# A change to a kernel

A Trainium2 kernel in raw Bass. Each change is traced through the code before it is run; then its result is given, and at the end why.

## The inputs

From the reference program:

~~~python
kernel_name = 'mk_sandwich_d2_jaxref_r8_55eb37'
~~~

The reference program's inputs, by name, type and shape:

~~~text
L0_attn_x: float32 [2, 1024, 256]
L0_attn_wq: float32 [256, 256]
L0_attn_wk: float32 [256, 64]
L0_attn_wv: float32 [256, 64]
L0_attn_wo: float32 [256, 256]
L0_ffn_W_fc: float32 [1024, 256]
L0_ffn_W_proj: float32 [256, 1024]
L1_attn_W_in: float32 [256, 1216]
L1_attn_W_out: float32 [512, 256]
L1_attn_dt_bias: float32 [64]
L1_attn_A_log: float32 [64]
L1_attn_D_param: float32 [64]
L1_attn_B_bias: float32 [64, 64]
L1_attn_C_bias: float32 [64, 64]
L1_attn_rope_freqs: float32 [64, 32]
L1_attn_norm_w: float32 [512]
L1_ffn_factors: float32 [8, 256, 256]
L1_ffn_bias: float32 [256]
~~~

## The kernel

This version passes the check below. Parts that the changes do not touch are left out, as marked.

~~~python
from contextlib import ExitStack
import numpy as np
import concourse.bass as bass
from concourse import mybir
F32 = mybir.dt.float32
BF16 = mybir.dt.bfloat16
I32 = mybir.dt.int32
ALU = mybir.AluOpType
ACT = mybir.ActivationFunctionType
AX = mybir.AxisListType.X
P = 128
BLOCKS = 4
ARENA = 39168
C = 256
KC = C // P
EPS_LN = 1e-5
H0, G0, D0, WIN = 16, 4, 16, 32
HPG = H0 // G0
SPLIT = 6 * D0
NEG = -1e30
QX_BANKS = ((0, 1, 2), (3, 6, 7))
MAX_BANKS = (0, 1, 5)
EPS_FF = float(np.finfo(np.float32).eps)
HID, GROUP = 1024, 64
HK = HID // P
HEADS, HD, NS = 64, 8, 64
DI = HEADS * HD
ROT = NS // 2
EPS_SS = 1e-6
Q = 64
PAIRS = HEADS // 2
ROUND = 1.5 * 2.0 ** 23
RANK = 8
def attention_plan(NT):
    def pieces(i):
        n = i + 1
        if n <= 4:
            nh = 4 // n
            return [(h, nh, 0, n) for h in range(0, H0, nh)]
        nh = 4 // (n - 4)
        return [p for h in range(0, H0, nh) for p in [(q, 1, 0, 4) for q in range(h, h + nh)] + [(h, nh, 4, n - 4)]]
# ... lines 42 to 68 left out
class Arena:
    def __init__(self, region):
        self.region, self.used = region, 0
    def take(self, *shape, dt=F32, parts=P):
        n = int(np.prod(shape))
        words = n if dt == F32 else (n + 1) // 2
        flat = self.region[0:parts, self.used:self.used + words]
        self.used += words
        if dt != F32:
            flat = flat.bitcast(dt)
        assert self.used <= self.region.shape[1], self.used
        if len(shape) == 1:
            return flat
        names = "abcdef"[:len(shape)]
        return flat.rearrange(f"p ({' '.join(names)}) -> p {' '.join(names)}", **dict(zip(names, shape)))
def build(nc, x, wq, wk, wv, wo, w_fc, w_proj, w_in, w_out, dt_bias, a_log, d_param, b_bias, c_bias, freqs, norm_w,
          factors, bias, ident_d, cos_d, sin_d, masks_d, reset_d, pick_d, spread_d, steps_d, heads_d, out):
    NB, T, _ = x.shape
    NT = T // P
# ... lines 88 to 91 left out
    with ctx:
        def sb(name, shape, dt=F32):
            return ctx.enter_context(nc.sbuf_tensor(name, shape, dt))
        def sem(name):
            return ctx.enter_context(nc.semaphore(name))
        PS = ctx.enter_context(nc.psum_tensor("PS", [P, 8, 512], F32))
        def psb(bank, n=1):
            return PS[:, bank, :].bitcast(BF16)
# ... lines 100 to 118 left out
        X = sb("X", [P, NT, C])
        S = sb("S", [P, NT, C])
        XN = S
        XT = sb("XT", [P, KC, T])
# ... lines 123 to 132 left out
        region = sb("region", [P, ARENA])
        sbl = sb
        arena = Arena(region)
        def sb(name, shape, dt=F32):
            return arena.take(*shape[1:], dt=dt, parts=shape[0])
        QT = sb("QT", [SPLIT + 3, H0, T], BF16)
        KT = sb("KT", [SPLIT + 3, G0, T], BF16)
        V = sb("V", [P, NT, G0, 32])
        VW = sb("VW", [P, NT, G0, 32])
        QK = sb("QK", [P, 2, 20, D0])
        RA = sb("RA", [P, 20, D0])
        RB = sb("RB", [P, 20, D0])
# ... lines 145 to 147 left out
        QX = sb("QX", [P, 2, 20, 6, D0], BF16)
        MB = sb("MB", [P, H0, 2])
        NM = sb("NM", [P, H0])
        NR = sb("NR", [P, H0])
        MX = sb("MX", [P, 3, H0], BF16)
        MS = sb("MS", [3 * H0, P], BF16)
        ML = sb("ML", [P, H0])
        PL = sb("PL", [P, H0 * WIN])
        PLE = sb("PLE", [P, H0 * WIN])
        PLT = sb("PLT", [P, H0 * WIN])
        PB = sb("PB", [P, 2 * G0, 512])
        OG = sb("OG", [P, 512])
        OL2 = sb("OL2", [P, 2, 512])
        RG = sb("RG", [P, 2, H0])
        AG = sb("AG", [P, C])
        AL = sb("AL", [P, C])
        AG2 = sb("AG2", [P, C])
        ATT = sb("ATT", [P, KC, P])
        attention_used = arena.used
        arena = Arena(region)
        hT = arena.take(HK, T)
        HQ = arena.take(HK, 512)
        RL = arena.take(2, 512)
        YF = arena.take(KC, 512)
        w1T = arena.take(KC, HID)
        w2T = arena.take(HK, C)
        w1T_d = nc.dram_tensor("w1T_scratch", (P, KC * HID), F32, kind="Internal").ap()
        w2T_d = nc.dram_tensor("w2T_scratch", (P, HK * C), F32, kind="Internal").ap()
        arena = Arena(region)
        fac = arena.take(KC, RANK, C)
        onesc = sbl("onesc", [P, 1])
        touch = sbl("touch", [P, 1])
        roundc = sbl("roundc", [P, 1])
        gs = sbl("gs", [P, NT])
        TW = arena.take(2, 2048)
        TWB = arena.take(2, 2048, dt=BF16)
        TR = arena.take(2, 2048, dt=BF16)
        TA = arena.take(2, 2048)
        TG = arena.take(2, 32)
        TGB = arena.take(2, 32, dt=BF16)
        TH = arena.take(2, 2, 32)
        bb = arena.take(2, 2, NS, parts=PAIRS)
        fr = arena.take(2, ROT, parts=PAIRS)
        ex = arena.take(4, 2, 2, ROT, parts=PAIRS)
        FR = arena.take(2, ROT, parts=PAIRS)
        FP = arena.take(3, 2, ROT, dt=BF16, parts=PAIRS)
        alog = arena.take(1)
        masks_f = arena.take(2 * P + H0 * WIN)
        arena.used = max(arena.used, attention_used)
        TWT = arena.take(2, 2048)
        steps_f = TWT[0:112, 0, 0:T]
        heads_f = TWT[:, 1, 0:4 * P]
        FE = arena.take(3, 8, P, dt=BF16, parts=PAIRS)
        ones_b = arena.take(T, dt=BF16)
        setup_used = arena.used
        arena = Arena(region)
        XS = arena.take(NT, DI)
        XV = arena.take(4, T)
        DT8 = arena.take(NT, HEADS)
        DTW = arena.take(NT, HEADS)
        ELT = arena.take(NT, HEADS)
        CD = arena.take(PAIRS, T // Q)
        MV = arena.take(PAIRS // 4, T, dt=BF16)
        shared = arena.used
        BCD = arena.take(NT, 3 * NS)
        BSQ = arena.take(NT, 2 * NS)
        DTA = arena.take(NT, HEADS)
        DTE = arena.take(NT, HEADS)
        WT = arena.take(NT, HEADS)
        BD = arena.take(NT, 4, P)
        DT = arena.take(NT, 2, HEADS)
        CUM = arena.take(T)
        LH = arena.take(T)
        LRES = arena.take(T)
        LP = arena.take(3, T, dt=BF16)
        ELH = arena.take(T)
        WH = arena.take(T)
        LCH = arena.take(PAIRS, T // Q)
        RST = arena.take(T)
        prep_used = arena.used
        arena.used = shared
        ZB = arena.take(T)
        T1 = arena.take(2, T)
        T2 = arena.take(2, T)
        PB1 = arena.take(2, T)
        PB2 = arena.take(T)
        PC1 = arena.take(2, T)
        PC2 = arena.take(T)
        BT = arena.take(2, NT, P)
        DD = arena.take(2, T)
        SS = arena.take(2, 16, 16)
        YT = arena.take(NT, 4, HD)
        YC = arena.take(2, 512)
        MT = S[:].rearrange("p t c -> p (t c)").rearrange("p (r t) -> p r t", r=2)
        arena.used = max(arena.used, setup_used, prep_used)
        DEC = arena.take(2, 16, 16)
        UI = arena.take(4, 2, 2, HD, NT)
        US = arena.take(2, NT, 2, 2, HD, 2)
        NL = arena.take(HEADS, Q, dt=BF16)
        steps = arena.take(T, dt=BF16)
        FZ = arena.take(PAIRS, P, dt=BF16)
        heads = arena.take(4, P, dt=BF16)
        arena.used = shared
        SZ = arena.take(2, DI)
        GT = arena.take(2, DI // P, P)
        GQ = arena.take(DI)
        parts_d = nc.dram_tensor("parts_scratch", (P, 4, T), BF16, kind="Internal").ap()
        turns_d = nc.dram_tensor("turns_scratch", (PAIRS, 3, 8, P), BF16, kind="Internal").ap()
        s_w = sem("weights_loaded")
        s_wt = sem("ff_weights_staged")
        s_wb = sem("bf16_identity_ready")
# ... lines 259 to 332 left out
        s_tkc = sem("decays_by_token_ready")
        s_lps = sem("parts_stored")
        s_fe = sem("turn_rates_ready")
        s_fes = sem("turn_rates_stored")
        s_fz = sem("turn_weights_loaded")
        s_fzz = sem("turn_weights_zeroed")
        s_kw = sem("loop_constants_loaded")
        s_kc = sem("loop_constants_ready")
        s_nl = sem("decay_weights_loaded")
        s_mv0 = sem("first_rows_loaded")
        s_mv = sem("rows_loaded")
        s_prep = sem("token_factors_ready")
        s_zm = sem("phases_ready")
        s_tr = sem("turns_rounded")
        s_zw = sem("turns_reduced")
        s_t1 = sem("sines_ready")
        s_t2 = [sem("swapped_loaded_0"), sem("swapped_loaded_1")]
        s_pm = sem("products_ready")
        s_bb = sem("rotated_b_ready")
        s_bc = sem("rotated_ready")
        s_tb = sem("b_transposed")
        s_g = sem("gram_ready")
        s_btc = sem("b_t_copied")
        s_u = sem("inputs_ready")
# ... lines 357 to 374 left out
        NLOAD = 22
        NCONST = 2
        LAST = PAIRS // 4 - 1
        def at(b, n, back=0):
            return b * PAIRS + (max(n - back, -1) + 1 if isinstance(n, int) else n - back + 1)
        @block.sync
        def _(sp):
# ... lines 382 to 400 left out
            ):
                sp.dma_start(dst, src, allow_slow_non_contiguous=True).then_inc(s_w, 16)
            sp.wait_ge(s_fe, 1)
            sp.dma_start(turns_d, FE).then_inc(s_fes, 16)
# ... lines 405 to 410 left out
            for k in range(4):
                for q in range(3):
                    r = 32 * q + 8 * k
                    sp.dma_start(FZ[r:r + 8].rearrange("r (i k) c -> r k i c", k=4)[:, k], rates[k, q]).then_inc(s_fz, 16)
            sp.dma_start(parts_d[:, 3, :], ones_b).then_inc(s_fz, 16)
            with sp.Fori(0, NB) as b:
                sp.wait_ge(s_out, b * 16)
                sp.dma_start(X[:], x[bass.ds(b, 1), :, :].rearrange("o (t p) c -> p (o t) c", p=P)).then_inc(s_x, 16)
                for i in range(NT):
                    sp.wait_ge(s_ms, b * NT + i + 1)
# ... lines 421 to 431 left out
                sp.wait_ge(s_lps, (b + 1) * 16)
                sp.wait_ge(s_fz, 13 * 16)
                cum = parts_d[0:HEADS].rearrange("(i q) a t -> (q a) i t", q=8)
                low = parts_d[HEADS:].rearrange("(i q) a t -> (q a) i t", q=8)
                for lo, hi, done in ((0, 1, s_mv0), (1, PAIRS // 4, s_mv)):
                    for q in range(3):
                        sp.dma_start(MV[32 * q:32 * q + 32, lo:hi], cum[:, lo:hi]).then_inc(done, 16)
                    sp.dma_start(MV[96:128, lo:hi], low[:, lo:hi]).then_inc(done, 16)
                    if lo == 0:
                        for a in range(3):
                            sp.dma_start(NL[64 + 16 * a:80 + 16 * a], parts_d[HEADS:, a].rearrange("h (k s) -> k h s", s=Q)
                                         ).then_inc(s_nl, 16)
                def swap(n, k):
                    sp.wait_ge(s_t1, at(b, n))
                    for q in range(4):
                        sp.dma_start(T2[32 * q:32 * q + 32, k % 2, :],
                                     T1[32 * (q ^ 1):32 * (q ^ 1) + 32, k % 2, :]).then_inc(s_t2[k % 2], 16)
                swap(0, 0)
                swap(1, 1)
                def slots(it, last):
                    for k in range(4):
                        if not (last and k >= 2):
                            swap(it * 4 + k + 2, k)
                slots(0, False)
                with sp.Fori(1, LAST) as it:
                    slots(it, False)
                slots(LAST, True)
                sp.wait_ge(s_res, b + 1)
                sp.dma_start(out[bass.ds(b, 1), :, :].rearrange("o (t p) c -> p (o t) c", p=P), X[:]).then_inc(s_out, 16)
            sp.wait_ge(s_out, 16 * NB)
        @block.gpsimd
        def _(pool):
            for z in (UI, US, DEC):
                nc.gpsimd.memset(z, 0.0)
                pool.drain()
            pool.drain().then_inc(s_zero, 1)
            nc.gpsimd.memset(FZ, 0.0)
            nc.gpsimd.memset(FE, 0.0)
            pool.drain()
            for j in range(2):
                nc.gpsimd.memset(FE[:, 0, 4 * j + 3, 64 * j:64 * j + ROT], 0.25)
            nc.gpsimd.memset(ones_b, 1.0)
            pool.drain().then_inc(s_fzz, 1)
            nc.gpsimd.memset(rate[0:64], 1.0)
            nc.gpsimd.memset(roundc[:], ROUND)
            nc.gpsimd.memset(onesc[:], 1.0).then_inc(s_zero, 1)
            pool.wait_ge(s_w, 16 * NLOAD)
            for w in range(2):
                v = bb[:, w].rearrange("r h (i two) -> r h i two", two=2)
                for half in range(2):
                    nc.gpsimd.tensor_copy(ex[:, 2 * w, :, half, :], v[:, :, :, 0])
                nc.gpsimd.tensor_scalar(ex[:, 2 * w + 1, :, 0, :], v[:, :, :, 1], -1.0, None, ALU.mult)
                nc.gpsimd.tensor_copy(ex[:, 2 * w + 1, :, 1, :], v[:, :, :, 1])
            pool.drain().then_inc(s_ex, 1)
            nc.gpsimd.tensor_scalar(FR, fr, 1.0 / (2.0 * np.pi), None, ALU.mult)
            pool.drain()
            for q in range(3):
                nc.gpsimd.tensor_copy(FP[:, q], FR)
                pool.drain()
                if q < 2:
                    nc.gpsimd.tensor_tensor(FR, FR, FP[:, q], ALU.subtract)
                    pool.drain()
                for j in range(2):
                    for half in range(2):
                        nc.gpsimd.tensor_copy(FE[:, q, 4 * j:4 * j + 3, 64 * j + 32 * half:64 * j + 32 * half + ROT],
                                              FP[:, q, j].unsqueeze(1).to_broadcast([PAIRS, 3, ROT]))
            pool.drain().then_inc(s_fe, 1)
            pool.wait_ge(s_wb, 1)
            nc.gpsimd.tensor_copy(NL[0:64], identb[0:64, 0:64].unsqueeze(1).to_broadcast([64, HEADS, Q]))
            pool.drain().then_inc(s_fzz, 1)
            pool.wait_ge(s_wtp, 8)
            pool.wait_ge(s_fs, 1)
            pool.wait_ge(s_rp, 1)
            with pool.Fori(0, NB) as b:
                pool.wait_ge(s_out, b * 16)
                nc.gpsimd.tensor_tensor(touch[:], onesc[:], onesc[:], ALU.mult)
                pool.drain()
                nc.gpsimd.memset(KT[SPLIT:SPLIT + 3, :, :], 1.0)
                pool.drain()
                for vt in (V, VW):
                    nc.gpsimd.memset(vt[:, :, :, D0 + 1:], 0.0)
                    pool.drain()
                    nc.gpsimd.memset(vt[:, :, :, D0:D0 + 1], 1.0)
                    pool.drain()
                pool.drain().then_inc(s_one, 1)
                for i in range(NT):
                    r = i % 2
                    pool.wait_ge(s_spl, b * NT + i + 1)
                    pool.wait_ge(s_qxt, b * NT + max(i - 1, 0))
                    nc.gpsimd.tensor_tensor(touch[:], onesc[:], onesc[:], ALU.mult)
                    kx = QX[:, r, H0:20]
                    for dst, part in (
                        (kx[:, :, 0:1, :], SP1), (kx[:, :, 3:4, :], SP1), (kx[:, :, 5:6, :], SP1),
                        (kx[:, :, 1:2, :], SP2), (kx[:, :, 4:5, :], SP2), (kx[:, :, 2:3, :], SP3),
                    ):
                        src = part[:, r, H0:20, :].unsqueeze(2)
                        last = nc.gpsimd.tensor_copy(dst, src)
                    pool.drain().then_inc(s_qx, 1)
                for half in range(2):
                    for k in range(1, HK):
                        pool.wait_ge(s_hq, b * 16 + half * HK + k + 1)
                        nc.gpsimd.tensor_tensor(HQ[:, 0], HQ[:, 0], HQ[:, k], ALU.add)
                        pool.drain()
                    pool.drain().then_inc(s_hs, 1)
                def slots(it):
                    for k in range(4):
                        n, r = it * 4 + k, k % 2
                        pool.wait_ge(s_pm, at(b, n))
                        nc.gpsimd.tensor_tensor(PB1[:, r], PB1[:, r], PB2, ALU.add).then_inc(s_bb, 1)
                        nc.gpsimd.tensor_tensor(PC1[:, r], PC1[:, r], PC2, ALU.add).then_inc(s_bc, 1)
                slots(0)
                with pool.Fori(1, LAST) as it:
                    slots(it)
                slots(LAST)
        @block.scalar
        def _(act):
            def transposed_input(b, block):
                for i in range(NT):
                    act.wait_ge(s_xtp, b * BLOCKS * NT + block * NT + i + 1)
                    nc.scalar.copy(XT[:, :, i * P:(i + 1) * P],
                                   PS[:, 6 + i % 2, 0:KC * P].rearrange("p (k t) -> p k t", k=KC)).then_inc(s_xt, 1)
# ... lines 553 to 570 left out
            with act.Fori(0, NB) as b:
# ... lines 572 to 603 left out
                for step in plan:
# ... lines 605 to 621 left out
                    elif kind == "flush":
                        act.wait_ge(s_pv, b * nunits + sum(s[0] == "score" and s[1] <= i for s in plan))
                        act.wait_ge(s_ot, b * NT + i)
                        nc.scalar.copy(OG[:], PS[:, 4, :]).then_inc(s_og, 1)
# ... lines 626 to 660 left out
                act.drain()
                nc.scalar.activation(DTE, DTE, ACT.Exp, scale=-1.0)
                act.drain()
                nc.scalar.activation(DTE, DTE, ACT.Ln, bias=1.0).then_inc(s_lg, 1)
                act.wait_ge(s_lh, b + 1)
                nc.scalar.activation(ELH[64:128], LH[64:128], ACT.Exp)
                nc.scalar.activation(WH[64:128], WH[64:128], ACT.Exp).then_inc(s_eh, 1)
                act.wait_ge(s_tk, b + 1)
                nc.scalar.copy(ELT, PS[:, 1, :].rearrange("p (t h) -> p t h", t=NT))
                nc.scalar.activation(CD, PS[:, 3, :].rearrange("p (r k) -> p r k", r=PAIRS), ACT.Exp)
                nc.scalar.copy(WT, PS[:, 2, :].rearrange("p (t h) -> p t h", t=NT)).then_inc(s_tkc, 1)
                for i in range(NT):
                    act.wait_ge(s_bdt, b * NT + i + 1)
                    nc.scalar.copy(XV[:, :, i * P:(i + 1) * P],
                                   PS[:, 6 + i % 2, :].rearrange("p (k t) -> p k t", k=4)).then_inc(s_xv, 1)
                def whole_turns(n, k):
                    act.wait_ge(s_zm, at(b, n))
                    act.wait_ge(s_pm, at(b, n, 2))
                    nc.scalar.activation(T1[:, k % 2], PS[:, 0:2, :].rearrange("p k t -> p (k t)"), ACT.Identity,
                                         bias=roundc[:], scale=1.0).then_inc(s_tr, 1)
                def sines(n, k):
                    act.wait_ge(s_zw, at(b, n))
                    nc.scalar.activation(T1[:, k % 2], ZB, ACT.Sin, scale=-6.283185).then_inc(s_t1, 1)
                def spread_decays(n, k):
                    act.wait_ge(s_ss, at(b, n, 2))
                    nc.scalar.copy(DEC[:, k % 2, :, 1:16],
                                   CD[:, bass.ds(n, 1), 0:15].to_broadcast([P, 16, 15])).then_inc(s_d0, 1)
                def turn_copy(n, k, half):
                    act.wait_ge(s_tb, at(b, n, 1) * 2 + 1 + half)
                    act.wait_ge(s_zc, at(b, n, 2))
                    nc.scalar.copy(BT[:, k % 2, 4 * half:4 * half + 4].rearrange("p t n -> p (t n)"),
                                   PS[:, 4, :]).then_inc(s_btc, 1)
                def decays(n, k):
                    act.wait_ge(s_dp, at(b, n))
                    act.wait_ge(s_mt, at(b, n, 2))
                    nc.scalar.activation(DD[:, k % 2], PS[:, 0:2, :].rearrange("p k t -> p (k t)"),
                                         ACT.Exp).then_inc(s_de, 1)
                def out_copy(n, k):
                    act.wait_ge(s_yt, at(b, n))
                    act.wait_ge(s_yi, at(b, n, 2))
                    nc.scalar.copy(YC[:, k % 2], PS[:, 6, :]).then_inc(s_yc, 1)
                def slots(it, first, last):
                    for k in range(4):
                        n = it * 4 + k
                        spread_decays(n, k)
                        if not (last and k >= 2):
                            whole_turns(n + 2, k)
                        turn_copy(n, k, 0)
                        if not (last and k >= 2):
                            sines(n + 2, k)
                        if not (first and k == 0):
                            out_copy(n - 1, k + 3)
                        decays(n, k)
                        turn_copy(n, k, 1)
                for k in range(2):
                    whole_turns(k, k)
                    sines(k, k)
                slots(0, True, False)
                with act.Fori(1, LAST) as it:
                    slots(it, False, False)
                slots(LAST, False, True)
                out_copy(PAIRS - 1, 1)
                for i in range(NT + 2):
                    if i < NT:
                        act.wait_ge(s_zp, b * NT + i + 1)
# ... lines 726 to 741 left out
        def _(dve):
            def moments(src, arrived=None):
                for i in range(NT):
                    if arrived is not None:
                        dve.wait_ge(s_s, arrived + i + 1)
                    nc.vector.bn_stats(bst[:, i, :], src[:, i, :])
                dve.drain()
                for i in range(NT):
                    nc.vector.bn_aggr(mv[:, i, :], bst[:, i, :])
                dve.drain()
# ... lines 752 to 766 left out
            def norm_input():
                moments(X)
                nc.vector.tensor_scalar(var[:, 0:NT], mv[:, :, 1], EPS_LN, None, ALU.add)
                dve.drain()
                root(rstd)
                for i in range(NT):
                    nc.vector.tensor_scalar(XN[:, i, :], X[:, i, :], mv[:, i, 0:1], rstd[:, i:i + 1], ALU.subtract,
                                            ALU.mult).then_inc(s_xn, 1)
            def norm_output(block, rms=False):
                if rms:
                    nc.vector.tensor_tensor(var[:, 0:NT], rstd[:, 0:NT], rstd[:, 0:NT], ALU.mult)
# ... lines 778 to 821 left out
            dve.drain()
            nc.vector.tensor_tensor(TW, TW, TA, ALU.subtract).then_inc(s_wq, 1)
            dve.wait_ge(s_w, 16 * NLOAD)
            nc.vector.tensor_reduce(fsum[:], fac.rearrange("p k r e -> p k e r"), AX, ALU.add)
# ... lines 826 to 831 left out
            with dve.Fori(0, NB) as b:
# ... lines 833 to 857 left out
                for step in plan:
# ... lines 859 to 865 left out
                    elif kind == "local1":
# ... lines 867 to 870 left out
                        nc.vector.tensor_tensor(PL[:].rearrange("p (h k) -> p h k", h=H0), sl,
                                                ML[:].unsqueeze(2).to_broadcast([P, H0, WIN]), ALU.subtract).then_inc(s_slu, 1)
                    elif kind == "local2":
                        dve.wait_ge(s_ple, b * NT + i + 1)
                        dve.wait_ge(s_ol, b * NT + i)
                        nc.vector.transpose(PLT[:], PLE[:]).then_inc(s_plt, 1)
                    elif kind == "split":
# ... lines 878 to 889 left out
                        dve.drain()
                        nc.vector.tensor_tensor(MX[:, 2, :], NR[:], MX[:, 1, :], ALU.subtract).then_inc(s_mx, 1)
                        dve.drain()
                    elif kind == "out1":
# ... lines 894 to 941 left out
                nc.vector.tensor_tensor(WH[64:128].rearrange("h (k s) -> h k s", s=Q),
                                        lh[:, :, Q - 1:Q].to_broadcast([HEADS, T // Q, Q]), lh, ALU.subtract).then_inc(s_lh, 1)
                nc.vector.tensor_copy(LP[:, 0], LH)
                nc.vector.memset(PS[:, 5, :], 0.0)
                dve.drain()
                nc.vector.tensor_tensor(LRES, LH, LP[:, 0], ALU.subtract)
                nc.vector.tensor_tensor(LCH[64:128], lh[:, :, Q - 1].unsqueeze(1).to_broadcast([HEADS, PAIRS, T // Q]),
                                        spread[64:128, 0:PAIRS].unsqueeze(2).to_broadcast([HEADS, PAIRS, T // Q]),
# ... lines 950 to 952 left out
                dve.drain()
                nc.vector.tensor_tensor(LP[:, 2], LRES, LP[:, 1], ALU.subtract).then_inc(s_lp, 1)
                for i in range(NT):
                    for w in range(2):
                        v = BCD[:, i, w * NS:(w + 1) * NS].rearrange("p (i two) -> p two i", two=2)
                        sc = rstd[:, 2 * i + w:2 * i + w + 1]
                        nc.vector.tensor_scalar(BD[:, i, 2 * w].rearrange("p (q i) -> p q i", i=ROT),
                                                v[:, 0:1].to_broadcast([P, 4, ROT]), sc, None, ALU.mult)
                        o = BD[:, i, 2 * w + 1].rearrange("p (h f i) -> p h f i", f=2, i=ROT)
                        vb = v[:, 1:2].to_broadcast([P, 2, ROT])
                        nc.vector.tensor_scalar(o[:, :, 0, :], vb, sc, -1.0, ALU.mult, ALU.mult)
                        last = nc.vector.tensor_scalar(o[:, :, 1, :], vb, sc, None, ALU.mult)
                    last.then_inc(s_bd, 1)
                dve.wait_ge(s_tkc, b + 1)
                nc.vector.tensor_tensor(DTW, DT8, WT, ALU.mult).then_inc(s_prep, 1)
                def reduce_turns(n, k):
                    dve.wait_ge(s_tr, at(b, n))
                    dve.wait_ge(s_t1, at(b, n, 1))
                    nc.vector.scalar_tensor_tensor(ZB, T1[:, k % 2], ROUND, PS[:, 0:2, :].rearrange("p k t -> p (k t)"),
                                                   ALU.subtract, ALU.subtract).then_inc(s_zw, 1)
                def products(n, k):
                    dve.wait_ge(s_t2[k % 2], b * PAIRS * 32 + (n - k % 2) * 32 + 64)
                    dve.wait_ge(s_g, at(b, n, 2))
                    dve.wait_ge(s_bc, at(b, n, 1))
                    dve.wait_ge(s_yt, at(b, n, 2))
                    g = lambda j: rows[:, j, bass.ds(n, 1)]
                    nc.vector.scalar_tensor_tensor(PB1[:, k % 2], XV[:, 0], g(0), T1[:, k % 2], ALU.add, ALU.mult)
                    nc.vector.scalar_tensor_tensor(PB2, XV[:, 1], g(1), T2[:, k % 2], ALU.add, ALU.mult)
                    nc.vector.scalar_tensor_tensor(PC1[:, k % 2], XV[:, 2], g(2), T1[:, k % 2], ALU.add, ALU.mult)
                    nc.vector.scalar_tensor_tensor(PC2, XV[:, 3], g(3), T2[:, k % 2], ALU.add, ALU.mult).then_inc(s_pm, 1)
                def inputs(n, k):
                    dve.wait_ge(s_zc, at(b, n, 3))
                    dve.wait_ge(s_yt, at(b, n, 3))
                    m = k // 2 % 2
                    x = XS[:, :, bass.ds(n * 16, 32)]
                    each = x.rearrange("p t (r h d) -> p t r h d", r=2, h=2)
                    all4 = x.rearrange("p t (e d) -> p t e d", d=HD)
                    for c in range(2):
                        for h in range(2):
                            q, t = slice(64 * c, 64 * c + 64), slice(64 * h, 64 * h + 64)
                            f = DT8[q, :, bass.ds(n * 2, 4)].rearrange("p t (r h) -> p t r h", h=2)[:, :, :, h]
                            nc.vector.tensor_tensor(UI[t, 2 * m:2 * m + 2, c, h].rearrange("p r d t -> p t r d"),
                                                    each[q, :, :, h], f.unsqueeze(3).to_broadcast([64, NT, 2, HD]), ALU.mult)
                    for c in range(2):
                        q = slice(64 * c, 64 * c + 64)
                        nc.vector.tensor_tensor(US[q, m, :, :, :, :, c].rearrange("p t r h d -> p t (r h) d"), all4[q],
                                                DTW[q, :, bass.ds(n * 2, 4)].unsqueeze(3).to_broadcast([64, NT, 4, HD]), ALU.mult)
                    dve.drain()
                    d = dpar[:, bass.ds(n * 2, 4)].unsqueeze(1).unsqueeze(3).to_broadcast([P, NT, 4, HD])
                    nc.vector.tensor_tensor(all4, all4, d, ALU.mult).then_inc(s_u, 2)
                def mixing(n, k):
                    dve.wait_ge(s_g, at(b, n))
                    dve.wait_ge(s_de, at(b, n))
                    dve.wait_ge(s_yt, at(b, n, 2))
                    nc.vector.tensor_tensor(MT[:, k % 2].rearrange("p (k t) -> p k t", k=2), PS[:, 2:4, :],
                                            DD[:, k % 2].rearrange("p (k t) -> p k t", k=2), ALU.mult).then_inc(s_mt, 1)
                    dve.wait_ge(s_zc, at(b, n))
                    dve.wait_ge(s_d0, at(b, n))
                    nc.vector.tensor_tensor_scan(SS[:, k % 2].rearrange("p e k -> p (e k)"),
                                                 DEC[:, k % 2].rearrange("p e k -> p (e k)"),
                                                 PS[:, 5, 15:271], 0.0, ALU.mult, ALU.add).then_inc(s_ss, 1)
                def pair_outputs(n):
                    dve.wait_ge(s_yi, at(b, n + 1))
                    e = ELT[:, :, bass.ds(n * 2, 4)].unsqueeze(3).to_broadcast([P, NT, 4, HD])
                    y = PS[:, 7, :].rearrange("p (y t e d) -> p y t e d", y=2, t=NT, d=HD)
                    nc.vector.tensor_tensor(YT, y[:, 0], e, ALU.mult)
                    dve.drain()
                    nc.vector.tensor_tensor(YT, YT, y[:, 1], ALU.add)
                    dve.drain()
                    own = XS[:, :, bass.ds(n * 16, 32)].rearrange("p t (e d) -> p t e d", d=HD)
                    nc.vector.tensor_tensor(own, own, YT, ALU.add).then_inc(s_yd, 2)
                def slots(it, first, last):
                    for k in range(4):
                        n = it * 4 + k
                        products(n, k)
                        if not (first and k == 0):
                            mixing(n - 1, k + 3)
                        if not (last and k >= 2):
                            reduce_turns(n + 2, k)
                        if k % 2 == 1 and not (first and k == 1):
                            pair_outputs(n - 3)
                        if k % 2 == 1 and not (last and k == 3):
                            inputs(n + 1, k + 1)
                reduce_turns(0, 0)
                reduce_turns(1, 1)
                inputs(0, 0)
                slots(0, True, False)
                with dve.Fori(1, LAST) as it:
                    slots(it, False, False)
                slots(LAST, False, True)
                mixing(PAIRS - 1, 3)
                pair_outputs(PAIRS - 2)
                for i in range(NT):
                    dve.wait_ge(s_sz, b * NT + i + 1)
# ... lines 1047 to 1051 left out
                moments(S, b * BLOCKS * NT + 2 * NT)
                norm_output(2, rms=True)
                norm_input()
                for i in range(NT):
# ... lines 1056 to 1070 left out
        def _(pe):
# ... lines 1072 to 1092 left out
            def transpose_input(b, block):
                for i in range(NT):
                    pe.wait_ge(s_xn, b * BLOCKS * NT + block * NT + i + 1)
                    pe.wait_ge(s_xt, b * BLOCKS * NT + block * NT + max(i - 1, 0))
                    for k in range(KC):
                        last = tr(PS[:, 6 + i % 2, k * P:(k + 1) * P], XN[:, i, k * P:(k + 1) * P], ident[:])
                    last.then_inc(s_xtp, 1)
                pe.wait_ge(s_xt, b * BLOCKS * NT + (block + 1) * NT)
            pe.wait_ge(s_rp, 1)
            pe.wait_ge(s_wtc, 8)
            with pe.Fori(0, NB) as b:
# ... lines 1104 to 1133 left out
                def out_products(n):
                    i, j = units[n * G0][1:3]
                    if j == 0:
                        pe.wait_ge(s_og, b * NT + i)
                    for g in range(G0):
                        v = n * G0 + g
                        pe.wait_ge(s_p, b * nunits + v + 1)
                        mm(PS[32 * g:32 * g + 32, 4, :], V[:, j, g, :], PB[:, v % (2 * G0), :], start=j == 0, stop=j == i,
                           tile_position=(0, 32 * g), skip_group_check=True).then_inc(s_pv, 1)
                for step in plan:
                    kind, i = step[:2]
# ... lines 1145 to 1276 left out
                pe.wait_ge(s_lc, b + 1)
                mm(PS[:, 3, :], spread[64:128, PAIRS:], LCH[64:128].rearrange("h r k -> h (r k)"),
                   start=True, stop=True).then_inc(s_tk, 1)
                for i in range(NT):
                    pe.wait_ge(s_bd, b * NT + i + 1)
                    pe.wait_ge(s_xv, b * NT + max(i - 1, 0))
                    for k in range(4):
                        last = tr(PS[:, 6 + i % 2, k * P:(k + 1) * P], BD[:, i, k, :], ident[:])
                    last.then_inc(s_bdt, 1)
                pe.wait_ge(s_tkc, b + 1)
                pe.wait_ge(s_xv, (b + 1) * NT)
                flat = lambda a: a.rearrange("r o c -> r (o c)")
                def phases(it, k):
                    n = it * 4 + k
                    pe.wait_ge(s_de, at(b, n, 3))
                    for half in range(2):
                        last = mm(PS[:, half, :], flat(FZ[0:96, bass.ds(n, 1), :]),
                                  flat(MV[0:96, bass.ds(it, 1), half * 512:(half + 1) * 512]), start=True, stop=True)
                    last.then_inc(s_zm, 1)
                def decay_args(it, k, ahead):
                    n = it * 4 + k
                    if ahead:
                        pe.wait_ge(s_zw, at(b, n + 2))
                    pe.wait_ge(s_de, at(b, n, 1))
                    for half in range(2):
                        t = slice(half * 512, (half + 1) * 512)
                        mm(PS[:, half, :], NL[0:112, bass.ds(n * 2, 2), :].rearrange("r h s -> r (h s)"), steps[0:112, t],
                           start=True, stop=False)
                        last = mm(PS[:, half, :], heads[:, k, :], flat(MV[:, bass.ds(it, 1), t]), start=False, stop=True)
                    last.then_inc(s_dp, 1)
                def turn(n, k, half):
                    r = k % 2
                    if half == 0:
                        pe.wait_ge(s_bb, at(b, n))
                    pe.wait_ge(s_btc, at(b, n, 1) * 2 + half)
                    for i in range(4 * half, 4 * half + 4):
                        last = tr(PS[:, 4, (i % 4) * P:(i % 4 + 1) * P], PB1[:, r, i * P:(i + 1) * P], ident[:])
                    last.then_inc(s_tb, 1)
                def gram(n, k, half):
# ... lines 1316 to 1320 left out
                    for i in range(4 * half, 4 * half + 4):
                        for h in range(2):
                            for c in range(2):
                                t = slice(i * P + 64 * c, i * P + 64 * c + 64)
                                q = slice(64 * h, 64 * h + 64)
                                last = mm(PS[q, 2 + half, (i % 4) * P + 64 * c:(i % 4) * P + 64 * c + 64],
                                          PB1[q, r, t], PC1[q, r, t], start=True, stop=True, tile_position=(64 * h, 64 * h))
                    if half == 1:
                        last.then_inc(s_g, 1)
                def chunk_sums(n, k):
                    pe.wait_ge(s_btc, at(b, n) * 2)
                    pe.wait_ge(s_u, at(b, n))
                    pe.wait_ge(s_ss, at(b, n, 1))
                    m, r = k // 2 % 2, k % 2
                    for i in range(NT):
                        for h in range(2):
                            w = 2 if i < NT - 1 else 1
                            to = PS[64 * h:64 * h + 64, 5, 16:272].rearrange("p (e k) -> p e k", k=16)
                            last = mm(to[:, 8 * h:8 * h + 8, 2 * i:2 * i + w], BT[:, r, i, 64 * h:64 * h + 64],
                                      US[:, m, i, r, h, :, 0:w], start=True, stop=True, tile_position=(0, 64 * h))
                    last.then_inc(s_zc, 1)
# ... lines 1342 to 1359 left out
                def turn_outputs(n, k):
                    r = k % 2
                    pe.wait_ge(s_yc, at(b, n))
                    if r == 0:
                        pe.wait_ge(s_yd, at(b, n, 1))
                    for q in range(4):
                        o = q % 2
                        for c in range(2):
                            k = q // 2 * 2 + c
                            to = PS[64 * o:64 * o + 64, 7, k * P:(k + 1) * P].rearrange("p (g r e) -> p g r e", g=4, r=2)
                            last = mm(to[:, :, r, :], YC[:, r, q * P + 64 * c:q * P + 64 * c + 64], pick[:, c, :],
                                      start=True, stop=True, tile_position=(0, 64 * o))
                    last.then_inc(s_yi, 1)
                def slots(it, first, last_):
                    for k in range(4):
                        n = it * 4 + k
                        if not (first and k == 0):
                            outputs(n - 1, k + 3)
                        turn(n, k, 0)
                        decay_args(it, k, not (last_ and k >= 2))
                        gram(n, k, 0)
                        turn(n, k, 1)
                        gram(n, k, 1)
                        if first and k == 0:
                            pe.wait_ge(s_mv, (b + 1) * 4 * 16)
                        if k == 0:
                            phases(it, 3)
                        elif not last_:
                            phases(it + 1, k - 1)
                        chunk_sums(n, k)
                        if not (first and k == 0):
                            turn_outputs(n - 1, k + 3)
                pe.wait_ge(s_fz, 13 * 16)
                pe.wait_ge(s_fzz, 2)
                pe.wait_ge(s_kc, 1)
                pe.wait_ge(s_mv0, (b + 1) * 4 * 16)
                for k in range(3):
                    if k:
                        pe.wait_ge(s_zw, b * PAIRS + k)
                    phases(0, k)
                pe.wait_ge(s_nl, (b + 1) * 3 * 16)
                slots(0, True, False)
                with pe.Fori(1, LAST) as it:
                    slots(it, False, False)
                slots(LAST, False, True)
                outputs(PAIRS - 1, 3)
                turn_outputs(PAIRS - 1, 3)
                pe.wait_ge(s_yd, (b + 1) * PAIRS)
                for i in range(NT + 2):
                    if i < NT:
                        pe.wait_ge(s_sz, b * NT + max(i - 1, 0))
                        for c in range(KC):
                            last = mm(PS[:, i % 2, :], XT[:, c, i * P:(i + 1) * P], w_in_s[:, c, 0:DI],
                                      start=c == 0, stop=c == KC - 1)
                        last.then_inc(s_zp, 1)
# ... lines 1415 to 1421 left out
                    if i > 1:
# ... lines 1423 to 1425 left out
                        for k in range(4):
                            last = mm(PS[:, 4 + n % 2, 0:C], GT[:, n % 2, k, :], w_out_s[:, k, :], start=k == 0, stop=k == 3)
                        last.then_inc(s_so, 1)
                transpose_input(b, 3)
# ... lines 1430 to 1434 left out
def constants(T):
    t = np.arange(T, dtype=np.float32)
    inv_freq = (1.0 / 10000.0 ** (np.arange(0, D0, 2, dtype=np.float32) / D0)).astype(np.float32)
    angles = t[:, None] * np.concatenate([inv_freq, inv_freq])[None, :]
    cos, sin = np.cos(angles).astype(np.float32), np.sin(angles).astype(np.float32)
    sin[:, 0:D0 // 2] *= -1
    by_tile = lambda a: np.ascontiguousarray(a.reshape(T // P, P, D0).transpose(1, 0, 2))
    r = np.arange(P)
    masks = np.concatenate([
        np.where(r[None, :] > r[:, None], NEG, 0.0),
        np.where(r[:, None] > r[None, :], NEG, 0.0),
        np.tile(np.where(np.arange(WIN)[None, :] > (r % WIN)[:, None], NEG, 0.0), (1, H0)),
    ], axis=1).astype(np.float32)
    return dict(
        ident=np.eye(P, dtype=np.float32), cos=by_tile(cos), sin=by_tile(sin), masks=masks,
        reset=np.where((r < HEADS)[:, None], 1.0, np.arange(T)[None, :] % Q != 0).astype(np.float32),
        pick=(r[:, None, None] == 32 * (r[None, None, 0:64] // 16) + 2 * (r[None, None, 0:64] % 16) + r[None, 0:2, None]
              ).astype(np.float32),
        spread=np.concatenate([r[0:HEADS, None] // 2 == r[None, 0:PAIRS], r[0:HEADS, None] % 2 == r[None, :] // 64],
                              axis=1).astype(np.float32),
        steps=np.concatenate([
            np.where(r[0:64, None] > np.arange(T)[None, :] % Q, NEG, 0.0),
            np.where(r[0:48, None] % 16 == np.arange(T)[None, :] // Q, -1.0, 0.0),
        ], axis=0).astype(np.float32),
        heads=np.stack([(r[:, None] >= 96) & ((r[:, None] - 96) // 8 == k) & (r[:, None] % 4 < 3)
                        & (r[:, None] % 8 // 4 == r[None, :] // 64) for k in range(4)], axis=1
                       ).reshape(P, 4 * P).astype(np.float32))
_INS = ["L0_attn_x", "L0_attn_wq", "L0_attn_wk", "L0_attn_wv", "L0_attn_wo", "L0_ffn_W_fc", "L0_ffn_W_proj",
        "L1_attn_W_in", "L1_attn_W_out", "L1_attn_dt_bias", "L1_attn_A_log", "L1_attn_D_param", "L1_attn_B_bias",
        "L1_attn_C_bias", "L1_attn_rope_freqs", "L1_attn_norm_w", "L1_ffn_factors", "L1_ffn_bias"]
_CONSTANTS = ["ident", "cos", "sin", "masks", "reset", "pick", "spread", "steps", "heads"]
def kernel(**inputs):
    import numpy as _np
    import concourse.bacc as _bacc
    from concourse import mybir as _mybir
    from concourse.bass_utils import run_bass_kernel_spmd as _run
    nc = _bacc.Bacc("TRN2", target_bir_lowering=False, num_devices=1)
    made = constants(inputs["L0_attn_x"].shape[1])
    arrays, args = {}, []
    for name in _INS + _CONSTANTS:
        a = _np.ascontiguousarray(inputs[name] if name in _INS else made[name])
        arrays[f"in_{name}_dram"] = a
        args.append(nc.dram_tensor(f"in_{name}_dram", a.shape, _mybir.dt.from_np(a.dtype), kind="ExternalInput").ap())
    shape = inputs["L0_attn_x"].shape
    args.append(nc.dram_tensor("out_0_dram", shape, _mybir.dt.float32, kind="ExternalOutput").ap())
    build(nc, *args)
# ... lines 1481 to 1483 left out
~~~

## The check

Each version is built for the chip and then run in the instruction-level simulator with its race detector on. The run must end, and the outputs must be finite and agree with the reference within bounds. A version can fail by a data race, a semaphore race, a deadlock, NaN or inf, wrong values, a read of memory that it has not written, or a refusal by the build. The simulator fills memory that was never written with NaN and refuses most reads of bytes that still belong to an earlier tile.

## Change 1, to the kernel above

~~~diff
--- before.py
+++ after.py
@@ -10,7 +10,7 @@
 AX = mybir.AxisListType.X
 P = 128
 BLOCKS = 4
-ARENA = 39168
+ARENA = 41600
 C = 256
 KC = C // P
 EPS_LN = 1e-5
@@ -177,7 +177,6 @@
         fac = arena.take(KC, RANK, C)
         onesc = sbl("onesc", [P, 1])
         touch = sbl("touch", [P, 1])
-        roundc = sbl("roundc", [P, 1])
         gs = sbl("gs", [P, NT])
         TW = arena.take(2, 2048)
         TWB = arena.take(2, 2048, dt=BF16)
@@ -226,7 +225,6 @@
         RST = arena.take(T)
         prep_used = arena.used
         arena.used = shared
-        ZB = arena.take(T)
         T1 = arena.take(2, T)
         T2 = arena.take(2, T)
         PB1 = arena.take(2, T)
@@ -246,6 +244,9 @@
         NL = arena.take(HEADS, Q, dt=BF16)
         steps = arena.take(T, dt=BF16)
         FZ = arena.take(PAIRS, P, dt=BF16)
+        NFZ = arena.take(PAIRS, P, dt=BF16)
+        whole = arena.take(2, P, dt=BF16, parts=1)
+        ones_r = arena.take(512, dt=BF16, parts=1)
         heads = arena.take(4, P, dt=BF16)
         arena.used = shared
         SZ = arena.take(2, DI)
@@ -343,8 +344,7 @@
         s_mv = sem("rows_loaded")
         s_prep = sem("token_factors_ready")
         s_zm = sem("phases_ready")
-        s_tr = sem("turns_rounded")
-        s_zw = sem("turns_reduced")
+        s_nz = sem("negative_turn_weights_ready")
         s_t1 = sem("sines_ready")
         s_t2 = [sem("swapped_loaded_0"), sem("swapped_loaded_1")]
         s_pm = sem("products_ready")
@@ -471,9 +471,11 @@
             for j in range(2):
                 nc.gpsimd.memset(FE[:, 0, 4 * j + 3, 64 * j:64 * j + ROT], 0.25)
             nc.gpsimd.memset(ones_b, 1.0)
+            nc.gpsimd.memset(whole[:, 0], ROUND)
+            nc.gpsimd.memset(whole[:, 1], -ROUND)
+            nc.gpsimd.memset(ones_r, 1.0)
             pool.drain().then_inc(s_fzz, 1)
             nc.gpsimd.memset(rate[0:64], 1.0)
-            nc.gpsimd.memset(roundc[:], ROUND)
             nc.gpsimd.memset(onesc[:], 1.0).then_inc(s_zero, 1)
             pool.wait_ge(s_w, 16 * NLOAD)
             for w in range(2):
@@ -533,6 +535,8 @@
                         nc.gpsimd.tensor_tensor(HQ[:, 0], HQ[:, 0], HQ[:, k], ALU.add)
                         pool.drain()
                     pool.drain().then_inc(s_hs, 1)
+                pool.wait_ge(s_fz, 13 * 16)
+                nc.gpsimd.tensor_scalar(NFZ[0:96], FZ[0:96], -1.0, None, ALU.mult).then_inc(s_nz, 1)
                 def slots(it):
                     for k in range(4):
                         n, r = it * 4 + k, k % 2
@@ -673,14 +677,11 @@
                     act.wait_ge(s_bdt, b * NT + i + 1)
                     nc.scalar.copy(XV[:, :, i * P:(i + 1) * P],
                                    PS[:, 6 + i % 2, :].rearrange("p (k t) -> p k t", k=4)).then_inc(s_xv, 1)
-                def whole_turns(n, k):
+                def sines(n, k):
                     act.wait_ge(s_zm, at(b, n))
                     act.wait_ge(s_pm, at(b, n, 2))
-                    nc.scalar.activation(T1[:, k % 2], PS[:, 0:2, :].rearrange("p k t -> p (k t)"), ACT.Identity,
-                                         bias=roundc[:], scale=1.0).then_inc(s_tr, 1)
-                def sines(n, k):
-                    act.wait_ge(s_zw, at(b, n))
-                    nc.scalar.activation(T1[:, k % 2], ZB, ACT.Sin, scale=-6.283185).then_inc(s_t1, 1)
+                    nc.scalar.activation(T1[:, k % 2], PS[:, 0:2, :].rearrange("p k t -> p (k t)"), ACT.Sin,
+                                         scale=-6.283185).then_inc(s_t1, 1)
                 def spread_decays(n, k):
                     act.wait_ge(s_ss, at(b, n, 2))
                     nc.scalar.copy(DEC[:, k % 2, :, 1:16],
@@ -704,16 +705,13 @@
                         n = it * 4 + k
                         spread_decays(n, k)
                         if not (last and k >= 2):
-                            whole_turns(n + 2, k)
+                            sines(n + 2, k)
                         turn_copy(n, k, 0)
-                        if not (last and k >= 2):
-                            sines(n + 2, k)
                         if not (first and k == 0):
                             out_copy(n - 1, k + 3)
                         decays(n, k)
                         turn_copy(n, k, 1)
                 for k in range(2):
-                    whole_turns(k, k)
                     sines(k, k)
                 slots(0, True, False)
                 with act.Fori(1, LAST) as it:
@@ -965,11 +963,6 @@
                     last.then_inc(s_bd, 1)
                 dve.wait_ge(s_tkc, b + 1)
                 nc.vector.tensor_tensor(DTW, DT8, WT, ALU.mult).then_inc(s_prep, 1)
-                def reduce_turns(n, k):
-                    dve.wait_ge(s_tr, at(b, n))
-                    dve.wait_ge(s_t1, at(b, n, 1))
-                    nc.vector.scalar_tensor_tensor(ZB, T1[:, k % 2], ROUND, PS[:, 0:2, :].rearrange("p k t -> p (k t)"),
-                                                   ALU.subtract, ALU.subtract).then_inc(s_zw, 1)
                 def products(n, k):
                     dve.wait_ge(s_t2[k % 2], b * PAIRS * 32 + (n - k % 2) * 32 + 64)
                     dve.wait_ge(s_g, at(b, n, 2))
@@ -1027,14 +1020,11 @@
                         products(n, k)
                         if not (first and k == 0):
                             mixing(n - 1, k + 3)
-                        if not (last and k >= 2):
-                            reduce_turns(n + 2, k)
                         if k % 2 == 1 and not (first and k == 1):
                             pair_outputs(n - 3)
                         if k % 2 == 1 and not (last and k == 3):
                             inputs(n + 1, k + 1)
-                reduce_turns(0, 0)
-                reduce_turns(1, 1)
+                dve.drain()
                 inputs(0, 0)
                 slots(0, True, False)
                 with dve.Fori(1, LAST) as it:
@@ -1290,13 +1280,16 @@
                     n = it * 4 + k
                     pe.wait_ge(s_de, at(b, n, 3))
                     for half in range(2):
-                        last = mm(PS[:, half, :], flat(FZ[0:96, bass.ds(n, 1), :]),
-                                  flat(MV[0:96, bass.ds(it, 1), half * 512:(half + 1) * 512]), start=True, stop=True)
+                        z, turns = PS[:, half, :], flat(MV[0:96, bass.ds(it, 1), half * 512:(half + 1) * 512])
+                        mm(z, flat(FZ[0:96, bass.ds(n, 1), :]), turns, start=True, stop=False)
+                        mm(z, whole[:, 0], ones_r, start=False, stop=False)
+                        mm(z, whole[:, 1], ones_r, start=False, stop=False)
+                        last = mm(z, flat(NFZ[0:96, bass.ds(n, 1), :]), turns, start=False, stop=True)
                     last.then_inc(s_zm, 1)
                 def decay_args(it, k, ahead):
                     n = it * 4 + k
                     if ahead:
-                        pe.wait_ge(s_zw, at(b, n + 2))
+                        pe.wait_ge(s_t1, at(b, n + 2))
                     pe.wait_ge(s_de, at(b, n, 1))
                     for half in range(2):
                         t = slice(half * 512, (half + 1) * 512)
@@ -1389,13 +1382,14 @@
                         chunk_sums(n, k)
                         if not (first and k == 0):
                             turn_outputs(n - 1, k + 3)
+                pe.wait_ge(s_nz, b + 1)
                 pe.wait_ge(s_fz, 13 * 16)
                 pe.wait_ge(s_fzz, 2)
                 pe.wait_ge(s_kc, 1)
                 pe.wait_ge(s_mv0, (b + 1) * 4 * 16)
                 for k in range(3):
                     if k:
-                        pe.wait_ge(s_zw, b * PAIRS + k)
+                        pe.wait_ge(s_t1, b * PAIRS + k)
                     phases(0, k)
                 pe.wait_ge(s_nl, (b + 1) * 3 * 16)
                 slots(0, True, False)
@@ -1468,7 +1462,7 @@
     import concourse.bacc as _bacc
     from concourse import mybir as _mybir
     from concourse.bass_utils import run_bass_kernel_spmd as _run
-    nc = _bacc.Bacc("TRN2", target_bir_lowering=False, num_devices=1)
+    nc = _bacc.Bacc("TRN2", target_bir_lowering=False, num_devices=1, dynamic_dma_scratch_size=4096)
     made = constants(inputs["L0_attn_x"].shape[1])
     arrays, args = {}, []
     for name in _INS + _CONSTANTS:
~~~

### Trace

1. The hunks, in order.
 - `ARENA` goes from 39168 to 41600 words.
 - `roundc` goes.
 - `ZB` goes, so every take after it from `shared` moves down 1024 words.
 - `NFZ`, `whole` and `ones_r` are taken beside `FZ`.
 - `s_tr` and `s_zw` go; `s_nz` comes.
 - Pool fills `whole` and `ones_r`, and per batch writes `NFZ[0:96]` and increments `s_nz`.
 - ACT drops `whole_turns`; `sines` reads PSUM banks 0 and 1 and writes `T1`.
 - DVE drops `reduce_turns`; a drain stands before `inputs(0, 0)`.
 - PE `phases` issues four matmuls per half; its `s_zw` waits become `s_t1` waits, and it waits on `s_nz`.
 - `Bacc` gets `dynamic_dma_scratch_size=4096`.

2. Space. `NFZ` takes 32*128/2 = 2048 words, `whole` 128, `ones_r` 256: together 2432 = 41600 - 39168. The arena growth is 9728 bytes per partition, while `roundc`, 4 bytes in itself, goes. The Trainium skill's SBUF page puts the descriptor scratch at 16 KiB; 4096 bytes would release 12288. The full total includes unseen allocations and cannot be formed. The printed pool block issues no DMA, so the smaller ring has no visible user.

3. Is the rounding on PE right? `ROUND` is 1.5*2^23, exact in BF16. Bank values go z, z+ROUND (fp32 spacing 1, so an integer is kept), round(z), then round(z)-z. The old `ZB` was (T1-ROUND)-z, the same value. Scale -6.283185 gives sin(2 pi z), with an argument within about pi. K=1 operands are `[1,128]` and `[1,512]`, N=512 fills one bank. Only the first matmul starts the group, and each half has its own bank. The four matmuls start at row 0, so no disjoint row tile is involved. The values hold.

4. Who writes the new operands? `whole` and `ones_r` are set before the drain that increments `s_fzz`; PE waits `s_fzz` 2. For `NFZ`, pool waits `s_fz` 13*16, which is 12 rate loads plus one store. It increments `s_nz` at the multiply, and PE waits b+1. In the next batch, pool's `s_out` wait follows the output DMA, which waits `s_res` after the batch's results. These reads have their writers.

5. Can the new waits lock? PE issues phases 0, waits `s_t1` b*32+1, issues 1, waits b*32+2, issues 2. ACT `sines(0,0)` needs `s_zm` b*32+1 and `s_pm` b*32; both are reachable. In slot 0 ACT `sines(2)` needs `s_zm` 3 and `s_pm` 1 (relative to b*32); `products(0)` needs the first swap only. PE `decay_args(0)` then waits `s_t1` 3. At n=15 it waits 18, reached by `sines(17)` after `products(15)`. For n=30 and 31 `ahead` is false. No cycle appears in the printed lines; `gram` and `outputs` are partly or wholly unseen.

6. `T1` and `T2` reuse in steady state: `sines(n+2)` waits `s_pm` n+1, after `products(n)`, which itself waited for the swap out of `T1[n%2]`. The next swap waits `s_t1` for n+2. The steady loop is ordered. PE overwrites banks 0 and 1 in `decay_args(n)` only after `sines(n+2)` has read them; `phases` waits the corresponding `s_de`.

7. Now the moved buffers, with T=1024 and NT=8 as the two 512 halves and `4 * half` groups imply. Words from `shared`, prep side: `BCD` 0-1536, `BSQ` to 2560, `DTA` to 3072, `DTE` to 3584, `WT` 3584-4096, `BD` 4096-8192, `DT` to 9216, `CUM` to 10240, `LH` to 11264, `LRES` to 12288, `LP` to 13824, `ELH` to 14848, `WH` to 15872, `LCH` to 16384, `RST` to 17408. Loop side now: `T1` 0-2048, `T2` 2048-4096, `PB1` to 6144, `PB2` to 7168, `PC1` to 9216, `PC2` to 10240, `BT` to 12288, `DD` to 14336, `SS` to 14848, `YT` to 15104, `YC` to 16128.

8. `T1` over `BCD`: does ACT overwrite it before DVE has read it? The reads make `BD`; each tile increments `s_bd`, PE transposes it, ACT copies it under `s_bdt`. `sines(0,0)` follows those copies. That overlap is ordered.

9. `T2[:, 1]` is 3072-4096 and covers all of `WT`. Its writer is `swap(1, 1)`, a DMA issued by SP after `sp.wait_ge(s_t1, at(b, n))`, value b*32+2. The reader is DVE: `nc.vector.tensor_tensor(DTW, DT8, WT, ALU.mult).then_inc(s_prep, 1)`, after `dve.wait_ge(s_tkc, b + 1)`. What orders that read before the DMA write? Formerly DVE's `reduce_turns` came after it in its strict FIFO queue and raised `s_zw`, for which ACT `sines` waited before raising `s_t1`. That link is gone.

10. Other routes from the `DTW` multiply, in batch 0:
 - `s_t1` 2 comes from ACT `sines(1,1)`, which waits `s_zm` 2 and `s_pm` 0.
 - `s_zm` 2 comes from PE `phases(0,1)`, behind `s_t1` 1, `s_nz` 1, `s_fz`, `s_fzz`, `s_kc`, `s_mv0`, `s_tkc`, `s_xv` and `s_de` 0.
 - `s_tkc` is raised by ACT before DVE reads `WT`.
 - `s_xv` reaches back to the last `s_bd`, which DVE raises before the multiply.
 - `s_mv0` reaches back through `s_lps` to stored parts, prepared by the earlier `s_lp`.
 - `s_nz` is pool after `s_hs`, with no wait on `s_prep`.
 The new `dve.drain()` orders `DTW` against `inputs` on DVE but signals no other engine. No printed line waits on `s_prep`. A PE wait on it ahead of `s_tk` would be circular; the unseen SP lines 421-431 precede the `s_lps` wait and are not guessed at.

11. Some of the other overlaps. `T2[:, 0]` over `BSQ` and `DTA` concerns earlier preparation, partly unseen. `PB1` and later products are written by DVE after its multiply and after PE's transposes. `BT` over `LH` follows `s_bb`; `DD` over `LP` follows `s_lps` through the loads; `SS` over `ELH` and `YT` over `WH` follow PE's transposes. None gives a second clear fault.

12. Weighing: the arithmetic, the constants and the loop waits hold. The fault met first is the unordered pair `WT` read by DVE against `T2[:, 1]` written by SP's DMA, just ahead of the first pair loop, in batch 0. Load latency may separate them in time, but no printed semaphore does. The forecast is a data race; the reservation is an unseen wait on `s_prep`.

Verdict before the run: it fails with a data race (chance of passing: 27 in 100).

### Result

The version failed with a data race.

~~~text
RaceCondition: Single-core race (core 0)
WRITE(region) without proper synchronization with prior op READ(region) which is DVE instruction #635, but this WRITE is only synchronized with DVE instructions through #634. The current op is SDMA packets on HWDGE queue of SP (qSPDynamicHW) engines 0,1,2,3,4,5,6,7,8,9,10,11,12,13,14,15 (#84 on engine 0).
Prior Instruction I-4048 : DVE TensorTensor wait:S[decays_by_token_ready]>=R[DVE_tmp_2550] out=[dt.float32@region_set+8704:[[41600, 128], [1, 512]]] in=[dt.float32@region_set+8192:[[41600, 128], [1, 512]], dt.float32@region_set+17920:[[41600, 128], [1, 512]]] op=AluOpType.mult  update:S[token_factors_ready]++1
Current Instruction I-204 :  SP DMACopy wait:S[sines_ready]>=R[SP_tmp_201] out=[dt.float32@region_set+17408:[[41600, 32], [1, 1024]]] in=[dt.float32@region_set+1346560:[[41600, 32], [1, 1024]]] queue=qSPDynamicHW mode=Copy oob_is_err=True cce_op=AluOpType.bypass single_packet=False ant_dge_precooked=False  update:S[swapped_loaded_1]+=16
~~~

## Trying a fix

Step 9 found this fault: DVE #635, the `DTW` multiply, reads `WT` at 17920; SP's `swap(1, 1)` writes `T2[32q:32q+32, 1]` from 17408, 1024 words. Its `sines_ready` wait covers DVE only through #634. SP needs `s_prep`, raised by that read.

~~~diff
--- before.py
+++ after.py
@@ -447,4 +447,5 @@
                         sp.dma_start(T2[32 * q:32 * q + 32, k % 2, :],
                                      T1[32 * (q ^ 1):32 * (q ^ 1) + 32, k % 2, :]).then_inc(s_t2[k % 2], 16)
+                sp.wait_ge(s_prep, b + 1)
                 swap(0, 0)
                 swap(1, 1)
~~~

SP now issues no swap until the multiply that reads `WT` has raised `s_prep`. That multiply needs `s_tkc`, which ACT raises without any swap, so the wait closes no cycle. One increment per batch matches `b + 1`, and the next increment follows on DVE. No space is added. The risk left is a second race hidden by the first, chiefly in unseen lines that leaned on the removed semaphores. Chance of passing: 83 in 100.

The patched version passed the check.

The pass confirms that this one wait is enough under the check; the patched version was not run on a chip. It cures the fault, because the multiply's own increment now precedes the DMA that overwrites its input. It gives up a possible overlap of `swap(0, 0)` with the multiply, although `T2[:, 0]` does not meet `WT`.

## Why change 1 failed

The rule is that a buffer laid over an earlier one may be written only when something orders that write after the earlier one's last read, such as a wait that covers the read or, where both are compute instructions of one engine, an explicit drain between them; the Trainium skill's architecture page calls unsynchronized concurrent access to the same memory a real hazard. In the passing kernel `T2[:, 0]` lay over `WT`, protected because `reduce_turns` followed the multiply on DVE. A chip has no order here either, so a late multiply would read overwritten factors. The failing version was not run on a chip.

The trace in hindsight. The forecast was right, and steps 9 and 10 decided it. The layout in step 7 agrees with the message: `T2[:, 1]` at 3072 and `WT` at 3584 from `shared` become 17408 and 17920 with `shared` at 14336. One clause of step 1 is too broad: of the takes after `ZB`, only `T1` to `YC` move down 1024 words. `DEC` and the takes after it start at the maximum with `prep_used`, which was already above the loop side (17408 against 17152 words from `shared`), and `SZ`, `GT` and `GQ` restart at `shared`. Step 7 uses the right addresses, so the forecast does not rest on that clause. The failing run settles the reservation about an unseen `s_prep` wait: none ordered this pair. Steps 5, 10 and 11 leaned partly on left-out lines, and step 7 inferred T=1024, which the message's offsets and lengths bear out. The patched version's pass, with only one wait added, settles under this check the doubts about rounding, space, deadlock and the other overlaps.

To carry over. When a stage between two engines is removed and buffers share an arena, list what its semaphore also ordered by queue position, then recompute the overlaps and look for what else orders each earlier read before the new write, such as a wait that covers the read or, between compute instructions of one engine, an explicit drain. A drain on the reading engine does not by itself hold back another engine's DMA.
